# A change to a kernel

A Trainium2 kernel in raw Bass for eight cores. Each change is traced through the code before it is run; then its result is given, and at the end why.

## The inputs

From the reference program:

~~~python
kernel_name = 'mk_decoder_preln_d1_seqx_r4_e43b97'
~~~

The reference program's inputs, by name, type and shape, before any split over the cores:

~~~text
x: float32 [16, 112, 512]
ctx_2048: float32 [16, 375, 512]
mask_BxS2_ik0: int32 [16, 375]
L0_attn_Wq: float32 [512, 512]
L0_attn_Wk: float32 [512, 512]
L0_attn_Wv: float32 [512, 512]
L0_attn_Wo: float32 [512, 512]
L0_attn_Wdown: float32 [32, 32]
L0_attn_Wup: float32 [32, 32]
L0_xattn_Wq: float32 [512, 512]
L0_xattn_bq: float32 [512]
L0_xattn_Wk: float32 [512, 512]
L0_xattn_bk: float32 [512]
L0_xattn_Wv: float32 [512, 512]
L0_xattn_bv: float32 [512]
L0_xattn_Wo: float32 [512, 512]
L0_xattn_bo: float32 [512]
L0_xattn_ln_gamma: float32 [512]
L0_xattn_ln_beta: float32 [512]
L0_xattn_residual_scale: float32 []
L0_ffn_W1: float32 [2048, 512]
L0_ffn_W2: float32 [512, 2048]
L0_ffn_W3: float32 [2048, 512]
~~~

## The kernel

This version passes the check below. Parts that the changes do not touch are left out, as marked.

~~~python
import math
from contextlib import ExitStack
import concourse.bass as bass
from concourse import mybir
F32 = mybir.dt.float32
F32R = mybir.dt.float32r
I32 = mybir.dt.int32
ALU = mybir.AluOpType
ACT = mybir.ActivationFunctionType
AX_X = mybir.AxisListType.X
CORES = 8
B, T, D = 16, 112, 512
NB = B // CORES
S = 375
H, DH = 16, 32
F = 2048
P = 128
KC = D // P
HQ = P // DH
PT = NB * T
QT = HQ * T
KT = 3
KP = S // KT
SE = S + 1
EPS = 1e-5
SCALE = float(DH) ** -0.5
CLIP = 50.0
TOP, BOTTOM = math.exp(CLIP), math.exp(-CLIP)
HC = 256
CHUNKS = F // HC
FT = F // P
HSCALE = float(F) ** -0.5
W2T = 4
PIECES = FT // W2T
UNITS = NB * HQ
TILES = NB * KT
TS = 5
ITEMS = [(j, c) for j, chunks in ((0, range(TS)), (1, range(TS - 1)), (0, range(TS, CHUNKS)), (1, range(TS - 1, CHUNKS))) for c in chunks]
LEVELS = [(width, j, n) for block in range(2) for j in range(NB)
          for width, n in ((2, 2 * block), (2, 2 * block + 1), (4, block)) + ((8, 0),) * block]
QUADS = (0, 2, 1, 3)
SLOT = {"wv": 1, "ctx0": 2, "xk": 3, "ctx1": 4, "wo": 6, "xv": 5, "xo": 0, "f0": 1, "f1": 3, "f2": 6, "f3": 2, "f4": 7, "f5": 4,
        "f6": 5, "f7": 0, "g0": 1, "g1": 3, "g2": 6, "g3": 2}
SPLITS = list(SLOT)
PLAIN = ["wq", "wk", "xq"]
SLOTS = 8
FREE = {"xo": (("q_ready", 2), ("k_ready", 2)), "f0": (("v_ready", 2),), "f1": (("ck_ready", 8),), "f2": (("y1_ready", 2),),
        "f3": (("cv_ready", 3),), "f4": (("cq_ready", 2),), "f5": (("cv_ready", 6),), "f6": (("cv_ready", 6),),
        "f7": (("y2_ready", 2),), "g0": (("rows_ready", TS + 1),), "g1": (("rows_ready", TS + 2),),
        "g2": (("rows_ready", TS + 3),), "g3": (("rows_ready", TS + 4),)}
LATE_SPLITS = {2: (("f5", 0),), 3: (("f5", 1),), 4: (("f6", 0),), 5: (("f6", 1),), 6: (("f7", 0),), 7: (("f7", 1), ("g0", 0)),
               8: (("g0", 1),), 9: (("g1", 0), ("g1", 1)), 10: (("g2", 0), ("g2", 1)), 12: (("g3", 0),), 14: (("g3", 1),)}
ROW_PARTS = ("wo", "xo")
WARM = (15, 1, 3)
def split_count(name, half):
    return 2 * SPLITS.index(name) + half + 1
def level_count(width, j, n):
    return 2 * LEVELS.index((width, j, n)) + 2
def f32(ap):
    return ap.bitcast(F32)
def three_pass(pe, out, w, m, start, stop, **kind):
    pe.matmul(out, w[0], m[0], start=start, stop=False, **kind)
    pe.matmul(out, w[0], m[1], start=False, stop=False, **kind)
    return pe.matmul(out, w[1], m[0], start=False, stop=stop, **kind)
def both(pair, *index):
    return [part[index] for part in pair]
SEMS = ("zeroed padded ones_done consts_done ident_in diag_in had_in small_in wide_in bo_in "
        "stats_done aggr_done veps_done rstd_done xn_done xt_ready x32_done xt_hi_done xt_lo_done "
        "folds_ready folds_done split_hi split_lo "
        "k_ready ks_done q_ready qraw_done qf_ready qs_done v_ready v_done "
        "ck_ready ck_done cv_ready cv_done "
# ... lines 72 to 77 left out
def build(nc, dram):
    with ExitStack() as scope:
        home = {}
        cursor = [nc.sbuf_base]
        def sb(name, shape, dt=F32):
            home[name] = -(-cursor[0] // 32) * 32
            cursor[0] = home[name] + 4 * math.prod(shape[1:])
            return nc.alloc_sbuf_tensor_at(name, shape, dt, offset=home[name])
        def over(name, first, at, shape, dt=F32):
            return nc.alloc_sbuf_tensor_at(name, shape, dt, offset=home[first] + 4 * at)
        def sem(name):
            return scope.enter_context(nc.semaphore(name))
        s = {n: sem(n) for n in SEMS}
        x_in = [sem(f"x_in_{j}") for j in range(NB)]
        arrived = {(n, h): sem(f"in_{n}_{h}") for n in PLAIN + SPLITS for h in range(2)}
        slots = [[sb(f"slot{n}_{part}", [P, KC * D], F32R) for part in ("hi", "lo")] for n in range(SLOTS)]
        raw = [over(f"raw{n}", f"slot{n}_lo", 0, [P, KC * D]) for n in range(SLOTS)]
        plain = {"wq": raw[0], "wk": over("wk_plain", "slot0_hi", 0, [P, KC * D]), "xq": raw[7]}
        x = sb("x", [T, NB, D])
        xn = sb("xn", [T, NB, D])
        xt = [sb(f"xt_{part}", [P, KC, PT], F32R) for part in ("hi", "lo")]
# ... lines 99 to 117 left out
        x32 = stage[:, 6080:6080 + KC * PT].rearrange("p (c n) -> p c n", c=KC)
# ... lines 119 to 130 left out
        hid = [over("hid_hi", "stage", 2 * FT * PT, [P, FT, PT], F32R), over("hid_lo", "stage", FT * PT, [P, FT, PT], F32R)]
# ... lines 132 to 134 left out
        bank = [scope.enter_context(nc.psum_tensor(f"bank{n}", [P, 512], F32)) for n in range(8)]
        def out_bank(j, pair):
            return bank[4 + 2 * j + pair]
# ... lines 138 to 143 left out
        def halves(name, half):
            src = raw[SLOT[name]]
            if name[:3] == "ctx":
                r = slice(2 * half, 2 * half + 2)
                return [a[:, 0:KC * SE].rearrange("p (c s) -> p c s", c=KC)[:, r, 0:S] for a in [src] + slots[SLOT[name]]]
            r = slice(half * KC * D // 2, (half + 1) * KC * D // 2)
            return [a[:, r] for a in [src] + slots[SLOT[name]]]
        block = scope.enter_context(nc.Block())
        @block.sync
        def _(sp):
            def load(name, parts=range(2)):
                for sem_name, value in FREE.get(name, ()):
                    sp.wait_ge(s[sem_name], value)
                for half in parts:
                    if name in ROW_PARTS:
                        src = dram[name].rearrange("(h r) (m n) -> r h m n", h=HQ, m=KC)
                        dst = raw[SLOT[name]][:].rearrange("p (h n) -> p h n", h=HQ)
                        two = slice(2 * half, 2 * half + 2)
                        for mt in range(KC):
                            sp.dma_start(dst[DH * mt:DH * (mt + 1), two], src[:, two, mt]).then_inc(arrived[name, half], 16)
                    elif name[:3] == "ctx":
                        src = dram[name].rearrange("p (c s) -> p c s", c=KC)[:, 2 * half:2 * half + 2]
                        sp.dma_start(halves(name, half)[0], src).then_inc(arrived[name, half], 16)
                    else:
                        n = KC * D // 2
                        dst = (plain[name] if name in PLAIN else raw[SLOT[name]])[:, half * n:(half + 1) * n]
                        sp.dma_start(dst, dram[name][:, half * n:(half + 1) * n]).then_inc(arrived[name, half], 16)
            for j in range(NB):
                sp.dma_start(x[:, j], dram["x"][:, j]).then_inc(x_in[j], 16)
            turns = [(name, half) for name in ("wq", "wk", "wv", "ctx0", "xk") for half in range(2)]
            for n, (name, half) in enumerate(turns):
                if n >= 2:
                    sp.wait_ge(arrived[turns[n - 2]], 16)
                load(name, (half,))
            for dst, name in ((bq[:], "bq"), (bk[:], "bk"), (mask[:], "mask")):
                sp.dma_start(dst, dram[name]).then_inc(s["small_in"], 16)
            sp.dma_start(rs[:], dram["rs"].to_broadcast([P, 1])).then_inc(s["small_in"], 16)
            load("ctx1")
            load("wo")
            load("xv")
            sp.dma_start(bv[:], dram["bv"].to_broadcast([KP, D])).then_inc(s["wide_in"], 16)
            load("xq")
            load("xo")
            sp.dma_start(bo, dram["bo"].to_broadcast([T, D])).then_inc(s["bo_in"], 16)
            sp.dma_start(had[:], dram["had"]).then_inc(s["had_in"], 16)
            sp.dma_start(gamma[:], dram["gamma"].to_broadcast([T, D])).then_inc(s["wide_in"], 16)
            sp.dma_start(beta[:], dram["beta"].to_broadcast([T, D])).then_inc(s["wide_in"], 16)
            for name in SPLITS[SPLITS.index("f0"):]:
                load(name)
            for j in range(NB):
                sp.wait_ge(s["out_ready"], j + 1)
                sp.dma_start(dram["out"][j], x[:, j]).then_inc(s["out_done"], 16)
            sp.wait_ge(s["out_done"], 16 * NB)
        @block.gpsimd
        def _(pool):
            inverted = [0]
            def inverse_deviation(r, j):
                inverted[0] += 1
                pool.wait_ge(s["aggr_done"], NB * r + j + 1)
                pool.tensor_tensor(veps[:, j:j + 1], mv[:, j, 1:2], eps[0:T, j:j + 1], ALU.add).then_inc(s["veps_done"], 1)
                pool.wait_ge(s["veps_done"], inverted[0])
                pool.tensor_tensor(rstd[:, j:j + 1], veps[:, j:j + 1], minus_half[0:T, j:j + 1], ALU.pow).then_inc(s["rstd_done"], 1)
            def normalise(u):
                pool.wait_ge(s["rtotal_done"], u + 1)
                pool.tensor_tensor(e[:, u % 4], e[:, u % 4], rtotal[:, u % 2].unsqueeze(2).to_broadcast([T, KC, T]),
                                   ALU.mult).then_inc(s["norm_done"], 1)
            def delta_scale(j):
                pool.wait_ge(s["yaggr_done"], j + 1)
                pool.tensor_scalar(ysc[:, j, 0:1], ymv[:, j, 1:2], rs2[0:T], EPS, ALU.mult, ALU.add).then_inc(s["ysc_step"], 1)
                pool.wait_ge(s["ysc_step"], 2 * j + 1)
                pool.tensor_tensor(ysc[:, j, 1:2], ysc[:, j, 0:1], minus_half[0:T, 0:1], ALU.pow).then_inc(s["ysc_step"], 1)
            def add_beta(j):
                pool.tensor_tensor(x[:, j], x[:, j], beta[:], ALU.add).then_inc(s["xb_done"], 1)
            pool.memset(ones[:], 1.0).then_inc(s["ones_done"], 1)
            pool.memset(down_bd, 0.0).then_inc(s["zeroed"], 1)
            pool.memset(up_bd, 0.0).then_inc(s["zeroed"], 1)
            pool.memset(eps[:], EPS).then_inc(s["consts_done"], 1)
            pool.memset(minus_half[:], -0.5).then_inc(s["consts_done"], 1)
            for n in range(NB):
                for part in context(n):
                    pool.memset(f32(part[:, :, S:SE]), 0.0).then_inc(s["padded"], 1)
            pool.wait_ge(s["consts_done"], 2)
            for j in range(NB):
                inverse_deviation(0, j)
            for u in range(UNITS):
                normalise(u)
            pool.wait_ge(s["wide_in"], 48)
            pool.wait_ge(s["rs_step"], 2)
            pool.tensor_scalar(gamma[:], gamma[:], rs[0:T], None, ALU.mult).then_inc(s["gamma_done"], 1)
            for j in range(NB):
                inverse_deviation(1, j)
            for j in range(NB):
                pool.wait_ge(s["xn_done"], NB + j + 1)
                add_beta(j)
            for j in range(NB):
                delta_scale(j)
                inverse_deviation(2, j)
        @block.tensor
        def _(pe):
            def split_ready(name, half=None):
                pe.wait_ge(s["split_lo"], split_count(name, 1 if half is None else half))
            def multiply_ones(times):
                for _ in range(times):
                    pe.matmul(bank[4][0:T, 0:T], ones[:], ones[:], start=True, stop=True)
            def transpose_x(r, j, out):
                pe.wait_ge(s["xn_done"], NB * r + j + 1)
                for c in range(KC):
                    last = pe.transpose(out[:, c * T:(c + 1) * T], xn[:, j, c * P:(c + 1) * P], ident[0:T, 0:T])
                last.then_inc(s["xt_ready"], 1)
            def project_plain(name, mts, out, ready):
                w = plain[name][:].rearrange("p (c d) -> p c d", c=KC)
                for c in range(KC):
                    if mts[0] == 0 and c % 2 == 0:
                        pe.wait_ge(arrived[name, c // 2], 16)
                    for o, mt in enumerate(mts):
                        last = pe.matmul(out[o // 2][:, o % 2 * PT:(o % 2 + 1) * PT], w[:, c, mt * P:(mt + 1) * P], x32[:, c],
                                         start=c == 0 and o % 2 == 0, stop=c == KC - 1, skip_group_check=True)
                        if c == KC - 1 and o % 2:
                            last.then_inc(s[ready], 1)
            def cross_query(j, out):
                w = plain["xq"][:].rearrange("p (c d) -> p c d", c=KC)
                for half in range(2):
                    pe.wait_ge(arrived["xq", half], 16)
                for mt in range(KC):
                    for c in range(KC):
                        last = pe.matmul(out[:, mt * T:(mt + 1) * T], w[:, c, mt * P:(mt + 1) * P], x32[:, c, j * T:(j + 1) * T],
                                         start=c == 0, stop=c == KC - 1)
                last.then_inc(s["cq_ready"], 1)
            def rows(name, j, out):
                w = weight(name)
                for c in range(KC):
                    last = three_pass(pe, out, both(xt, slice(None), c, slice(j * T, (j + 1) * T)), both(w, slice(None), c), c == 0, c == KC - 1)
                return last
            def context_keys(n, mt):
                w, ctx, out = weight("xk"), context(n), bank[4 + mt % 2]
                for c in range(KC):
                    last = three_pass(pe, out[:, 0:SE], both(w, slice(None), c, slice(mt * P, (mt + 1) * P)),
                                      both(ctx, slice(None), c), c == 0, c == KC - 1)
                last.then_inc(s["ck_ready"], 1)
            def context_values(n, kt, out):
                w, ctx = weight("xv"), context(n)
                for c in range(KC):
                    last = three_pass(pe, out[0:KP, :], both(ctx, slice(None), c, slice(kt * KP, (kt + 1) * KP)),
                                      both(w, slice(None), c), c == 0, c == KC - 1)
                last.then_inc(s["cv_ready"], 1)
# ... lines 289 to 312 left out
            def fold_outputs(j):
                pe.wait_ge(s["oraw_done"], j + 1)
                pe.matmul(bank[6 + j][:, 0:QT], fold_v[:], oraw[:, j], start=True, stop=True).then_inc(s["of_ready"], 1)
            def self_output(j, out):
                split_ready("wo")
                pe.wait_ge(s["ot_lo_done"], j + 1)
                rows("wo", j, out[0:T, :]).then_inc(s["y1_ready"], 1)
            def cross_scores(n):
                j, kt = n // KT, n % KT
                for mt in range(KC):
                    for h in range(HQ):
                        if mt == 0 and n:
                            pe.wait_ge(s["cexp_done"], HQ * (n - 1) + h + 1)
                        r = slice(DH * h, DH * (h + 1))
                        last = pe.matmul(bank[h][0:KP, mt * T:(mt + 1) * T], k2[r, j, mt, kt * KP:(kt + 1) * KP],
                                         q2[r, mt, j * T:(j + 1) * T], start=True, stop=True)
                        if mt == KC - 1:
                            last.then_inc(s["cs_ready"], 1)
            def cross_attend(n):
                j, kt = n // KT, n % KT
                for h in range(HQ):
                    out = out_bank(j, h // 2)
                    pe.wait_ge(s["clip_done"], HQ * n + h + 1)
                    for sums in range(2):
                        at = (2 * sums + h % 2) * T
                        for mt in range(KC):
                            head = mt * HQ + h
                            w = ones[:, 0:DH] if sums else v2[:, j, kt, head * DH:(head + 1) * DH]
                            last = pe.matmul(out[DH * mt:DH * (mt + 1), at:at + T], w, e2[:, n % 2, h, mt * T:(mt + 1) * T],
                                             start=kt == 0 and at == 0, stop=kt == KT - 1, skip_group_check=True)
                last.then_inc(s["cav_ready"], 1)
# ... lines 344 to 363 left out
            def turn(p):
                pe.wait_ge(s["rhf_done"], p + 1)
                if p >= 2:
                    pe.wait_ge(s["near_step"], 2 * (p - 1))
                for t in range(2):
                    last = pe.transpose(bank[4 + p % 2][:, t * T:(t + 1) * T], rows_h[:, p % 2, t * P:(t + 1) * P], ident[0:T, 0:T])
                last.then_inc(s["turned"], 1)
            def hadamard(p):
                pe.wait_ge(s["ht_done"], p + 1)
                pe.matmul(bank[4 + p % 2][:, PT:2 * PT], had[:], ht[:, p % 2], start=True, stop=True).then_inc(s["hd_ready"], 1)
            def down(j, quad, parts=range(4)):
                pe.wait_ge(s["hid_lo_done"], KC * j + QUADS.index(quad) + 1)
                for f in (4 * quad + part for part in parts):
                    group, t = f // 8, f % 8
                    name = f"g{t // 2}"
                    split_ready(name, group)
                    at = group * 2 * D + t % 2 * D
                    last = three_pass(pe, bank[6 + j][0:T, :], both(hid, slice(None), f, slice(j * T, (j + 1) * T)),
                                      [part[:, at:at + D] for part in slots[SLOT[name]]], f == 0, f == FT - 1)
                if quad == QUADS[-1]:
                    last.then_inc(s["y3_ready"], 1)
            pe.wait_ge(s["ones_done"], 1)
            multiply_ones(WARM[0])
            pe.wait_ge(s["ident_in"], 16)
            for j in range(NB):
                transpose_x(0, j, bank[6 + j])
                multiply_ones(WARM[1 + j])
            pe.wait_ge(s["x32_done"], 2)
            project_plain("wq", (0, 1, 2, 3), (bank[2], bank[3]), "q_ready")
            pe.wait_ge(s["diag_in"], 16 * 2 * HQ)
            pe.matmul(bank[5][:, 0:P], down_bd, down_bd, start=True, stop=True)
            pe.matmul(bank[5][:, P:2 * P], down_bd, up_bd, start=True, stop=True).then_inc(s["folds_ready"], 1)
            project_plain("wk", (0, 1), (bank[0],), "k_ready")
            pe.wait_ge(s["folds_done"], 2)
            for half in range(2):
                pe.wait_ge(s["qraw_done"], half + 1)
                pe.matmul(bank[6 + half][:, 0:2 * PT], fold_q[:], qraw[:, 2 * half:2 * half + 2].rearrange("p c n -> p (c n)"),
                          start=True, stop=True).then_inc(s["qf_ready"], 1)
            project_plain("wk", (2, 3), (bank[1],), "k_ready")
            split_ready("wv")
            pe.wait_ge(s["xt_lo_done"], 2)
            rows("wv", 0, bank[4][0:T, :]).then_inc(s["v_ready"], 1)
            pe.wait_ge(s["ks_done"], 2)
            pe.wait_ge(s["qs_done"], 2)
            scores(range(HQ))
            rows("wv", 1, bank[5][0:T, :]).then_inc(s["v_ready"], 1)
            pe.wait_ge(s["padded"], 2 * NB)
            split_ready("xk")
# ... lines 412 to 415 left out
            for u in range(UNITS):
# ... lines 417 to 424 left out
                else:
                    pe.wait_ge(*((s["ck_done"], 8) if u == 6 else (s["x1_done"], 1)))
                    context_values(0, u - 6, bank[5 - u % 2])
                attend(u)
# ... lines 429 to 437 left out
            context_values(0, 2, bank[5])
            fold_outputs(1)
            pe.wait_ge(s["cv_done"], 2)
            pe.wait_ge(s["x32_done"], 3)
            cross_query(0, bank[4])
            self_output(1, bank[6])
            pe.wait_ge(s["pt_done"], UNITS)
# ... lines 445 to 452 left out
            context_values(1, 1, bank[7])
            cross_scores(2)
            cross_attend(1)
            pe.wait_ge(s["x32_done"], 4)
            cross_query(1, bank[6])
            cross_attend(2)
            pe.wait_ge(s["cv_done"], 5)
# ... lines 460 to 470 left out
            pe.wait_ge(s["cexp_done"], HQ * TILES)
            pe.wait_ge(s["xt_lo_done"], 3)
            pe.wait_ge(s["had_in"], 16)
            for p in range(len(ITEMS)):
                if p == TS - 1:
                    transpose_x(2, 1, out_bank(1, 1))
                if p == TS:
                    pe.wait_ge(s["xt_lo_done"], 4)
                up_rows(p, range(2))
                if p >= 2:
# ... lines 481 to 487 left out
                if p >= 2:
                    hadamard(p - 1)
            last = len(ITEMS) - 1
            down(0, QUADS[0], (0, 1))
            turn(last)
            down(0, QUADS[0], (2, 3))
            hadamard(last)
            for quad in QUADS[1:]:
                down(0, quad)
            for quad in QUADS:
                down(1, quad)
        @block.scalar
        def _(act):
            def split_hi(name, half):
                src, hi, _ = halves(name, half)
                act.wait_ge(arrived[name, half], 16 * KC if name in ROW_PARTS else 16)
                act.activation(hi, src, ACT.Copy).then_inc(s["split_hi"], 1)
            def own_x_hi(j):
                act.wait_ge(s["x32_done"], j + 1)
                act.activation(xt[0][:, :, j * T:(j + 1) * T], x32[:, :, j * T:(j + 1) * T], ACT.Copy).then_inc(s["xt_hi_done"], 1)
            def raw_queries(half):
                act.wait_ge(s["q_ready"], half + 1)
                act.activation(qraw[:, 2 * half:2 * half + 2].rearrange("p c n -> p (c n)"), bank[2 + half][:, 0:2 * PT],
                               ACT.Copy).then_inc(s["qraw_done"], 1)
            def own_keys(half):
                act.wait_ge(s["k_ready"], half + 1)
                act.activation(ks[:, 2 * half:2 * half + 2].rearrange("p c n -> p (c n)"), bank[half][:, 0:2 * PT],
                               ACT.Copy).then_inc(s["ks_done"], 1)
            def own_queries(half):
                act.wait_ge(s["qf_ready"], half + 1)
                act.activation(qs[:, 2 * half:2 * half + 2].rearrange("p c n -> p (c n)"), bank[6 + half][:, 0:2 * PT],
                               ACT.Copy).then_inc(s["qs_done"], 1)
            def own_values(j):
                act.wait_ge(s["v_ready"], j + 1)
                act.activation(v[:, j], bank[4 + j][0:T, :], ACT.Copy).then_inc(s["v_done"], 1)
            def context_keys(i):
                n, mt = i // KC, i % KC
                act.wait_ge(s["ck_ready"], i + 1)
                act.activation(k2[:, n, mt], bank[4 + mt % 2][:, 0:SE], ACT.Identity, bias=bk[:, mt:mt + 1]).then_inc(s["ck_done"], 1)
            def exp(u):
                act.wait_ge(s["sub_done"], u + 1)
                act.activation(e[:, u % 4], e[:, u % 4], ACT.Exp, scale=SCALE).then_inc(s["exp_done"], 1)
# ... lines 530 to 545 left out
            def cross_query(j, src):
                act.wait_ge(s["cq_ready"], j + 1)
                for mt in range(KC):
                    last = act.activation(q2[:, mt, j * T:(j + 1) * T], src[:, mt * T:(mt + 1) * T], ACT.Identity, bias=bq[:, mt:mt + 1])
                last.then_inc(s["q2_done"], 1)
# ... lines 551 to 568 left out
            def rows_gate(p):
                act.wait_ge(s["rows_ready"], p + 1)
                if p >= 2:
                    act.wait_ge(s["rhf_done"], p - 1)
                act.activation(gs[:, p % 2], bank[p % 4][0:T, 0:HC], ACT.Silu).then_inc(s["rsilu_done"], 1)
            def turned(p):
                act.wait_ge(s["turned"], p + 1)
                if p >= 2:
                    act.wait_ge(s["hd_ready"], p - 1)
                act.activation(ht[:, p % 2], bank[4 + p % 2][:, 0:PT], ACT.Copy).then_inc(s["ht_done"], 1)
            def odd(p):
                j, c = ITEMS[p]
                act.wait_ge(s["hd_ready"], p + 1)
                act.activation(fly[1][:, 2 * c + 1, j * T:(j + 1) * T], bank[4 + p % 2][:, PT + T:2 * PT], ACT.Copy).then_inc(s["odd_done"], 1)
            def hidden_hi(j):
                act.wait_ge(s["fly_step"], level_count(8, j, 0))
                for quad in QUADS:
                    part = slice(4 * quad, 4 * quad + 4), slice(j * T, (j + 1) * T)
                    act.activation(hid[0][:, part[0], part[1]], fly[1][:, part[0], part[1]], ACT.Copy).then_inc(s["hid_hi_done"], 1)
            act.dma_start(ident[:], dram["ident"]).then_inc(s["ident_in"], 16)
            act.wait_ge(s["zeroed"], 2)
            for g in range(HQ):
                r = slice(DH * g, DH * g + DH)
                act.dma_start(down_bd[r, r], dram["wdown_t"]).then_inc(s["diag_in"], 16)
                act.dma_start(up_bd[r, r], dram["wup"]).then_inc(s["diag_in"], 16)
            for j in range(NB):
                own_x_hi(j)
            raw_queries(0)
            split_hi("wv", 0)
            raw_queries(1)
            split_hi("wv", 1)
            split_hi("ctx0", 0)
            own_keys(0)
            own_queries(0)
            own_queries(1)
            split_hi("ctx0", 1)
            own_keys(1)
            split_hi("xk", 0)
            split_hi("xk", 1)
            own_values(0)
            exp(0)
            exp(1)
            own_values(1)
            split_hi("ctx1", 0)
            act.wait_ge(s["small_in"], 64)
            context_keys(0)
# ... lines 615 to 667 left out
            for p in range(len(ITEMS)):
# ... lines 669 to 676 left out
                    turned(0)
                if p >= 2:
                    odd(p - 1)
                if p == 13:
                    hidden_hi(0)
                for name, half in LATE_SPLITS.get(p, ()):
                    split_hi(name, half)
# ... lines 684 to 687 left out
        def _(dve):
            def split_lo(name, half):
                src, hi, lo = halves(name, half)
                dve.wait_ge(s["split_hi"], split_count(name, half))
                dve.tensor_tensor(lo, src, f32(hi), ALU.subtract).then_inc(s["split_lo"], 1)
            def statistics(r, j):
                n = NB * r + j
                dve.bn_stats(st[:, j], x[:, j]).then_inc(s["stats_done"], 1)
                dve.wait_ge(s["stats_done"], n + 1)
                dve.memset(fence[:], 0.0)
                dve.bn_aggr(mv[:, j], st[:, j]).then_inc(s["aggr_done"], 1)
            def apply(r, j):
                dve.wait_ge(s["rstd_done"], NB * r + j + 1)
                dve.tensor_scalar(xn[:, j], x[:, j], mv[:, j, 0:1], rstd[:, j:j + 1], ALU.subtract, ALU.mult).then_inc(s["xn_done"], 1)
            def own_x(j):
                dve.wait_ge(s["xt_ready"], j + 1)
                dve.tensor_copy(x32[:, :, j * T:(j + 1) * T], bank[6 + j][:, 0:QT].rearrange("p (c t) -> p c t", c=KC)).then_inc(s["x32_done"], 1)
            def own_x_lo(j):
                dve.wait_ge(s["xt_hi_done"], j + 1)
                dve.tensor_tensor(xt[1][:, :, j * T:(j + 1) * T], x32[:, :, j * T:(j + 1) * T], f32(xt[0][:, :, j * T:(j + 1) * T]),
                                  ALU.subtract).then_inc(s["xt_lo_done"], 1)
            def x_lo(j):
                dve.wait_ge(s["xt_hi_done"], NB + j + 1)
                dve.tensor_tensor(xt[1][:, :, j * T:(j + 1) * T], out_bank(j, 1)[:, 0:QT].rearrange("p (c t) -> p c t", c=KC),
                                  f32(xt[0][:, :, j * T:(j + 1) * T]), ALU.subtract).then_inc(s["xt_lo_done"], 1)
            def context_values(i, src):
                dve.wait_ge(s["cv_ready"], i + 1)
                dve.tensor_tensor(v2[:, i // KT, i % KT], src[0:KP, :], bv[:], ALU.add).then_inc(s["cv_done"], 1)
            def from_maximum(u):
                scores = bank[u % HQ][0:T, 0:QT].rearrange("t (c k) -> t c k", c=KC)
# ... lines 718 to 720 left out
                if u >= 4:
                    dve.wait_ge(s["pt_ready"], u - 3)
                dve.tensor_tensor(e[:, u % 4], scores, mx[:, u % 2].unsqueeze(2).to_broadcast([T, KC, T]), ALU.subtract).then_inc(s["sub_done"], 1)
            def invert_total(u):
                dve.wait_ge(s["exp_done"], u + 1)
# ... lines 726 to 780 left out
            def near(p):
                j, c = ITEMS[p]
                a, b = bank[4 + p % 2][:, PT:PT + T], fly[1][:, 2 * c + 1, j * T:(j + 1) * T]
                dve.wait_ge(s["odd_done"], p + 1)
                dve.tensor_tensor(fly[0][:, 2 * c, j * T:(j + 1) * T], a, b, ALU.add).then_inc(s["near_step"], 1)
                dve.tensor_tensor(fly[0][:, 2 * c + 1, j * T:(j + 1) * T], a, b, ALU.subtract).then_inc(s["near_step"], 1)
            def level(width, j, n):
                before = LEVELS.index((width, j, n))
                f = slice(2 * width * n, 2 * width * (n + 1))
                src, dst = (fly[i][:, f, j * T:(j + 1) * T].rearrange("p (two s) t -> p two s t", two=2) for i in ((0, 1) if width != 4 else (1, 0)))
                if width == 2:
                    dve.wait_ge(s["near_step"], 2 * ITEMS.index((j, 2 * n + 1)) + 2)
                if before:
                    dve.wait_ge(s["fly_step"], 2 * before)
                dve.tensor_tensor(dst[:, 0], src[:, 0], src[:, 1], ALU.add).then_inc(s["fly_step"], 1)
                dve.tensor_tensor(dst[:, 1], src[:, 0], src[:, 1], ALU.subtract).then_inc(s["fly_step"], 1)
            def flies(p):
                near(p)
                j, c = ITEMS[p]
                if c % 2:
                    level(2, j, c // 2)
                if c % 4 == 3:
                    level(4, j, c // 4)
                if c == CHUNKS - 1:
                    level(8, j, 0)
            def hidden_lo(j):
                for i, quad in enumerate(QUADS):
                    part = slice(4 * quad, 4 * quad + 4), slice(j * T, (j + 1) * T)
                    dve.wait_ge(s["hid_hi_done"], KC * j + i + 1)
                    dve.tensor_tensor(hid[1][:, part[0], part[1]], fly[1][:, part[0], part[1]], f32(hid[0][:, part[0], part[1]]),
                                      ALU.subtract).then_inc(s["hid_lo_done"], 1)
            def add_ffn(j):
                dve.wait_ge(s["y3_ready"], j + 1)
                dve.tensor_tensor(x[:, j], bank[6 + j][0:T, :], x[:, j], ALU.add).then_inc(s["out_ready"], 1)
            for j in range(NB):
                dve.wait_ge(x_in[j], 16)
                statistics(0, j)
            for j in range(NB):
                apply(0, j)
            for j in range(NB):
                own_x(j)
            for j in range(NB):
                own_x_lo(j)
            dve.wait_ge(s["folds_ready"], 1)
            dve.tensor_copy(fold_q[:], bank[5][:, 0:P]).then_inc(s["folds_done"], 1)
            dve.tensor_copy(fold_v[:], bank[5][:, P:2 * P]).then_inc(s["folds_done"], 1)
# ... lines 827 to 917 left out
            for p in range(2, len(ITEMS)):
# ... lines 919 to 921 left out
                if p == 2:
                    flies(0)
                    apply(2, 1)
                if p == 14:
                    hidden_lo(0)
                flies(p - 1)
                for name, half in LATE_SPLITS.get(p, ()):
                    split_lo(name, half)
            flies(len(ITEMS) - 1)
            hidden_lo(1)
            for j in range(NB):
                add_ffn(j)
def layouts(i):
    import numpy as np
    def stationary(w):
        return w.T.reshape(KC, P, D).transpose(1, 0, 2).reshape(P, KC * D)
    def column(v):
        return v.reshape(KC, P).T
    def hidden(w):
        return w.T.reshape(KC, P, CHUNKS, HC).transpose(2, 1, 0, 3).reshape(CHUNKS, P, KC * HC)
    h = np.ones((1, 1), np.float32)
    while h.shape[0] < P:
        h = np.block([[h, h], [h, -h]])
    w1, w3 = hidden(i["L0_ffn_W1"]), hidden(i["L0_ffn_W3"])
    w2 = i["L0_ffn_W2"].T.reshape(2, PIECES, W2T // 2, P, D).transpose(1, 3, 0, 2, 4).reshape(PIECES, P, W2T * D)
    shared = {
        "wq": stationary(i["L0_attn_Wq"]), "wk": stationary(i["L0_attn_Wk"]), "wv": stationary(i["L0_attn_Wv"]),
        "wo": stationary(i["L0_attn_Wo"]), "wdown_t": i["L0_attn_Wdown"].T, "wup": i["L0_attn_Wup"],
        "xq": stationary(i["L0_xattn_Wq"]), "xk": stationary(i["L0_xattn_Wk"]), "xv": stationary(i["L0_xattn_Wv"]),
        "xo": stationary(i["L0_xattn_Wo"]), "bq": column(i["L0_xattn_bq"]), "bk": column(i["L0_xattn_bk"]),
        "bv": i["L0_xattn_bv"].reshape(1, D), "bo": i["L0_xattn_bo"].reshape(1, D), "gamma": i["L0_xattn_ln_gamma"].reshape(1, D),
        "beta": i["L0_xattn_ln_beta"].reshape(1, D), "rs": i["L0_xattn_residual_scale"].reshape(1, 1),
        "ident": np.eye(P, dtype=np.float32), "had": h,
    }
    for c in range(CHUNKS):
        shared[f"f{c}"] = np.concatenate([w1[c], w3[c]], axis=1)
    for p in range(PIECES):
        shared[f"g{p}"] = w2[p]
    cores = []
    for core in range(CORES):
        r = slice(core * NB, (core + 1) * NB)
        own = {"x": i["x"][r].transpose(1, 0, 2), "mask": i["mask_BxS2_ik0"][r].reshape(NB, KT, KP).transpose(2, 0, 1).reshape(KP, NB * KT)}
        for n in range(NB):
            own[f"ctx{n}"] = i["ctx_2048"][core * NB + n].T.reshape(KC, P, S).transpose(1, 0, 2).reshape(P, KC * S)
        cores.append({"in_" + n: np.ascontiguousarray(a) for n, a in {**shared, **own}.items()})
    return cores
def kernel(**inputs):
# ... lines 969 to 973 left out
    dram = {n[3:]: nc.dram_tensor(n, a.shape, mybir.dt.from_np(a.dtype), kind="ExternalInput").ap() for n, a in cores[0].items()}
    dram["out"] = nc.dram_tensor("out", (NB, T, D), F32, kind="ExternalOutput").ap()
# ... lines 976 to 979 left out
~~~

## The check

Each version is built for the chip and then run in the instruction-level simulator with its race detector on. The run must end, and the outputs must be finite and agree with the reference within bounds. A version can fail by a data race, a semaphore race, a deadlock, NaN or inf, wrong values, a read of memory that it has not written, or a refusal by the build. The simulator fills memory that was never written with NaN and refuses most reads of bytes that still belong to an earlier tile.

## Change 1, to the kernel above

~~~diff
--- before.py
+++ after.py
@@ -39,17 +39,16 @@
 LEVELS = [(width, j, n) for block in range(2) for j in range(NB)
           for width, n in ((2, 2 * block), (2, 2 * block + 1), (4, block)) + ((8, 0),) * block]
 QUADS = (0, 2, 1, 3)
-SLOT = {"wv": 1, "ctx0": 2, "xk": 3, "ctx1": 4, "wo": 6, "xv": 5, "xo": 0, "f0": 1, "f1": 3, "f2": 6, "f3": 2, "f4": 7, "f5": 4,
+SLOT = {"wk": 7, "wv": 1, "ctx0": 2, "xk": 3, "ctx1": 4, "wo": 6, "xv": 5, "xo": 0, "f0": 1, "f1": 3, "f2": 6, "f3": 2, "f4": 7, "f5": 4,
         "f6": 5, "f7": 0, "g0": 1, "g1": 3, "g2": 6, "g3": 2}
 SPLITS = list(SLOT)
-PLAIN = ["wq", "wk", "xq"]
 SLOTS = 8
-FREE = {"xo": (("q_ready", 2), ("k_ready", 2)), "f0": (("v_ready", 2),), "f1": (("ck_ready", 8),), "f2": (("y1_ready", 2),),
+FREE = {"xq": (("k_ready", 2),), "xo": (("q_ready", 2),), "f0": (("v_ready", 2),), "f1": (("ck_ready", 8),), "f2": (("y1_ready", 2),),
         "f3": (("cv_ready", 3),), "f4": (("cq_ready", 2),), "f5": (("cv_ready", 6),), "f6": (("cv_ready", 6),),
         "f7": (("y2_ready", 2),), "g0": (("rows_ready", TS + 1),), "g1": (("rows_ready", TS + 2),),
         "g2": (("rows_ready", TS + 3),), "g3": (("rows_ready", TS + 4),)}
 LATE_SPLITS = {2: (("f5", 0),), 3: (("f5", 1),), 4: (("f6", 0),), 5: (("f6", 1),), 6: (("f7", 0),), 7: (("f7", 1), ("g0", 0)),
-               8: (("g0", 1),), 9: (("g1", 0), ("g1", 1)), 10: (("g2", 0), ("g2", 1)), 12: (("g3", 0),), 14: (("g3", 1),)}
+               8: (("g0", 1),), 9: (("g1", 0), ("g1", 1)), 10: (("g2", 0),), 11: (("g2", 1),), 12: (("g3", 0),), 14: (("g3", 1),)}
 ROW_PARTS = ("wo", "xo")
 WARM = (15, 1, 3)
 def split_count(name, half):
@@ -65,7 +64,7 @@
 def both(pair, *index):
     return [part[index] for part in pair]
 SEMS = ("zeroed padded ones_done consts_done ident_in diag_in had_in small_in wide_in bo_in "
-        "stats_done aggr_done veps_done rstd_done xn_done xt_ready x32_done xt_hi_done xt_lo_done "
+        "stats_done aggr_done veps_done rstd_done xn_done xt_ready x32_done wq_hi wq_lo xt_hi_done xt_lo_done "
         "folds_ready folds_done split_hi split_lo "
         "k_ready ks_done q_ready qraw_done qf_ready qs_done v_ready v_done "
         "ck_ready ck_done cv_ready cv_done "
@@ -89,10 +88,11 @@
             return scope.enter_context(nc.semaphore(name))
         s = {n: sem(n) for n in SEMS}
         x_in = [sem(f"x_in_{j}") for j in range(NB)]
-        arrived = {(n, h): sem(f"in_{n}_{h}") for n in PLAIN + SPLITS for h in range(2)}
+        arrived = {(n, h): sem(f"in_{n}_{h}") for n in SPLITS + ["xq"] for h in range(2)}
+        wq_in = [sem(f"in_wq_{c}") for c in range(KC)]
         slots = [[sb(f"slot{n}_{part}", [P, KC * D], F32R) for part in ("hi", "lo")] for n in range(SLOTS)]
         raw = [over(f"raw{n}", f"slot{n}_lo", 0, [P, KC * D]) for n in range(SLOTS)]
-        plain = {"wq": raw[0], "wk": over("wk_plain", "slot0_hi", 0, [P, KC * D]), "xq": raw[7]}
+        xq = raw[7][:].rearrange("p (c d) -> p c d", c=KC)
         x = sb("x", [T, NB, D])
         xn = sb("xn", [T, NB, D])
         xt = [sb(f"xt_{part}", [P, KC, PT], F32R) for part in ("hi", "lo")]
@@ -166,14 +166,17 @@
                         sp.dma_start(halves(name, half)[0], src).then_inc(arrived[name, half], 16)
                     else:
                         n = KC * D // 2
-                        dst = (plain[name] if name in PLAIN else raw[SLOT[name]])[:, half * n:(half + 1) * n]
+                        dst = raw[7 if name == "xq" else SLOT[name]][:, half * n:(half + 1) * n]
                         sp.dma_start(dst, dram[name][:, half * n:(half + 1) * n]).then_inc(arrived[name, half], 16)
             for j in range(NB):
                 sp.dma_start(x[:, j], dram["x"][:, j]).then_inc(x_in[j], 16)
-            turns = [(name, half) for name in ("wq", "wk", "wv", "ctx0", "xk") for half in range(2)]
+            for c in range(KC):
+                if c:
+                    sp.wait_ge(x_in[0] if c == 1 else x_in[1] if c == 2 else wq_in[0], 16)
+                sp.dma_start(raw[0][:, c * D:(c + 1) * D], dram["wq"][:, c * D:(c + 1) * D]).then_inc(wq_in[c], 16)
+            turns = [(name, half) for name in ("wk", "wv", "ctx0", "xk") for half in range(2)]
             for n, (name, half) in enumerate(turns):
-                if n >= 2:
-                    sp.wait_ge(arrived[turns[n - 2]], 16)
+                sp.wait_ge(wq_in[n + 1] if n < 3 else arrived[turns[n - 3]], 16)
                 load(name, (half,))
             for dst, name in ((bq[:], "bq"), (bk[:], "bk"), (mask[:], "mask")):
                 sp.dma_start(dst, dram[name]).then_inc(s["small_in"], 16)
@@ -190,10 +193,10 @@
             sp.dma_start(beta[:], dram["beta"].to_broadcast([T, D])).then_inc(s["wide_in"], 16)
             for name in SPLITS[SPLITS.index("f0"):]:
                 load(name)
-            for j in range(NB):
-                sp.wait_ge(s["out_ready"], j + 1)
-                sp.dma_start(dram["out"][j], x[:, j]).then_inc(s["out_done"], 16)
-            sp.wait_ge(s["out_done"], 16 * NB)
+            for n, (j, d) in enumerate(((0, slice(0, D)), (1, slice(0, HC)), (1, slice(HC, D)))):
+                sp.wait_ge(s["out_ready"], n + 1)
+                sp.dma_start(dram["out"][j][:, d], x[:, j, d]).then_inc(s["out_done"], 16)
+            sp.wait_ge(s["out_done"], 16 * 3)
         @block.gpsimd
         def _(pool):
             inverted = [0]
@@ -250,23 +253,30 @@
                 for c in range(KC):
                     last = pe.transpose(out[:, c * T:(c + 1) * T], xn[:, j, c * P:(c + 1) * P], ident[0:T, 0:T])
                 last.then_inc(s["xt_ready"], 1)
-            def project_plain(name, mts, out, ready):
-                w = plain[name][:].rearrange("p (c d) -> p c d", c=KC)
+            def project(name, mts, out, ready):
+                w = [part[:].rearrange("p (c d) -> p c d", c=KC) for part in slots[0 if name == "wq" else SLOT[name]]]
                 for c in range(KC):
-                    if mts[0] == 0 and c % 2 == 0:
-                        pe.wait_ge(arrived[name, c // 2], 16)
-                    for o, mt in enumerate(mts):
-                        last = pe.matmul(out[o // 2][:, o % 2 * PT:(o % 2 + 1) * PT], w[:, c, mt * P:(mt + 1) * P], x32[:, c],
-                                         start=c == 0 and o % 2 == 0, stop=c == KC - 1, skip_group_check=True)
-                        if c == KC - 1 and o % 2:
-                            last.then_inc(s[ready], 1)
+                    if name == "wq":
+                        pe.wait_ge(s["wq_lo"], c + 1)
+                    elif mts[0] == 0 and c % 2 == 0:
+                        split_ready(name, c // 2)
+                    for low in range(2):
+                        if name == "wq" and c == 0:
+                            pe.wait_ge(s["xt_lo_done" if low else "xt_hi_done"], NB)
+                        for o, mt in enumerate(mts):
+                            at, m = out[o // 2][:, o % 2 * PT:(o % 2 + 1) * PT], slice(mt * P, (mt + 1) * P)
+                            first, done = c == 0 and low == 0 and o % 2 == 0, c == KC - 1 and low == 1
+                            last = pe.matmul(at, w[0][:, c, m], xt[low][:, c], start=first, stop=done, skip_group_check=True)
+                            if not low:
+                                pe.matmul(at, w[1][:, c, m], xt[0][:, c], start=False, stop=False, skip_group_check=True)
+                            if done and o % 2:
+                                last.then_inc(s[ready], 1)
             def cross_query(j, out):
-                w = plain["xq"][:].rearrange("p (c d) -> p c d", c=KC)
                 for half in range(2):
                     pe.wait_ge(arrived["xq", half], 16)
                 for mt in range(KC):
                     for c in range(KC):
-                        last = pe.matmul(out[:, mt * T:(mt + 1) * T], w[:, c, mt * P:(mt + 1) * P], x32[:, c, j * T:(j + 1) * T],
+                        last = pe.matmul(out[:, mt * T:(mt + 1) * T], xq[:, c, mt * P:(mt + 1) * P], x32[:, c, j * T:(j + 1) * T],
                                          start=c == 0, stop=c == KC - 1)
                 last.then_inc(s["cq_ready"], 1)
             def rows(name, j, out):
@@ -371,15 +381,16 @@
             def hadamard(p):
                 pe.wait_ge(s["ht_done"], p + 1)
                 pe.matmul(bank[4 + p % 2][:, PT:2 * PT], had[:], ht[:, p % 2], start=True, stop=True).then_inc(s["hd_ready"], 1)
-            def down(j, quad, parts=range(4)):
+            def down(j, quad, out, parts=range(4), d=slice(0, D), alone=False):
                 pe.wait_ge(s["hid_lo_done"], KC * j + QUADS.index(quad) + 1)
                 for f in (4 * quad + part for part in parts):
                     group, t = f // 8, f % 8
                     name = f"g{t // 2}"
                     split_ready(name, group)
                     at = group * 2 * D + t % 2 * D
-                    last = three_pass(pe, bank[6 + j][0:T, :], both(hid, slice(None), f, slice(j * T, (j + 1) * T)),
-                                      [part[:, at:at + D] for part in slots[SLOT[name]]], f == 0, f == FT - 1)
+                    last = three_pass(pe, out[0:T, d], both(hid, slice(None), f, slice(j * T, (j + 1) * T)),
+                                      [part[:, at + d.start:at + d.stop] for part in slots[SLOT[name]]], f == 0 or alone and f % 4 == 0, f == FT - 1,
+                                      skip_group_check=True)
                 if quad == QUADS[-1]:
                     last.then_inc(s["y3_ready"], 1)
             pe.wait_ge(s["ones_done"], 1)
@@ -388,20 +399,18 @@
             for j in range(NB):
                 transpose_x(0, j, bank[6 + j])
                 multiply_ones(WARM[1 + j])
-            pe.wait_ge(s["x32_done"], 2)
-            project_plain("wq", (0, 1, 2, 3), (bank[2], bank[3]), "q_ready")
+            project("wq", (0, 1, 2, 3), (bank[2], bank[3]), "q_ready")
             pe.wait_ge(s["diag_in"], 16 * 2 * HQ)
             pe.matmul(bank[5][:, 0:P], down_bd, down_bd, start=True, stop=True)
             pe.matmul(bank[5][:, P:2 * P], down_bd, up_bd, start=True, stop=True).then_inc(s["folds_ready"], 1)
-            project_plain("wk", (0, 1), (bank[0],), "k_ready")
+            project("wk", (0, 1), (bank[0],), "k_ready")
             pe.wait_ge(s["folds_done"], 2)
             for half in range(2):
                 pe.wait_ge(s["qraw_done"], half + 1)
                 pe.matmul(bank[6 + half][:, 0:2 * PT], fold_q[:], qraw[:, 2 * half:2 * half + 2].rearrange("p c n -> p (c n)"),
                           start=True, stop=True).then_inc(s["qf_ready"], 1)
-            project_plain("wk", (2, 3), (bank[1],), "k_ready")
+            project("wk", (2, 3), (bank[1],), "k_ready")
             split_ready("wv")
-            pe.wait_ge(s["xt_lo_done"], 2)
             rows("wv", 0, bank[4][0:T, :]).then_inc(s["v_ready"], 1)
             pe.wait_ge(s["ks_done"], 2)
             pe.wait_ge(s["qs_done"], 2)
@@ -438,7 +447,7 @@
             context_values(0, 2, bank[5])
             fold_outputs(1)
             pe.wait_ge(s["cv_done"], 2)
-            pe.wait_ge(s["x32_done"], 3)
+            pe.wait_ge(s["x32_done"], 1)
             cross_query(0, bank[4])
             self_output(1, bank[6])
             pe.wait_ge(s["pt_done"], UNITS)
@@ -453,7 +462,7 @@
             context_values(1, 1, bank[7])
             cross_scores(2)
             cross_attend(1)
-            pe.wait_ge(s["x32_done"], 4)
+            pe.wait_ge(s["x32_done"], 2)
             cross_query(1, bank[6])
             cross_attend(2)
             pe.wait_ge(s["cv_done"], 5)
@@ -488,14 +497,16 @@
                 if p >= 2:
                     hadamard(p - 1)
             last = len(ITEMS) - 1
-            down(0, QUADS[0], (0, 1))
+            down(0, QUADS[0], bank[6], (0, 1))
             turn(last)
-            down(0, QUADS[0], (2, 3))
+            down(0, QUADS[0], bank[6], (2, 3))
             hadamard(last)
             for quad in QUADS[1:]:
-                down(0, quad)
-            for quad in QUADS:
-                down(1, quad)
+                down(0, quad, bank[6])
+            for quad in QUADS[:-1]:
+                down(1, quad, bank[7])
+            down(1, QUADS[-1], bank[7], d=slice(0, HC))
+            down(1, QUADS[-1], bank[4], d=slice(HC, D), alone=True)
         @block.scalar
         def _(act):
             def split_hi(name, half):
@@ -503,8 +514,12 @@
                 act.wait_ge(arrived[name, half], 16 * KC if name in ROW_PARTS else 16)
                 act.activation(hi, src, ACT.Copy).then_inc(s["split_hi"], 1)
             def own_x_hi(j):
-                act.wait_ge(s["x32_done"], j + 1)
-                act.activation(xt[0][:, :, j * T:(j + 1) * T], x32[:, :, j * T:(j + 1) * T], ACT.Copy).then_inc(s["xt_hi_done"], 1)
+                act.wait_ge(s["xt_ready"], j + 1)
+                act.activation(xt[0][:, :, j * T:(j + 1) * T], bank[6 + j][:, 0:QT].rearrange("p (c t) -> p c t", c=KC),
+                               ACT.Copy).then_inc(s["xt_hi_done"], 1)
+            def query_weight_hi(c):
+                act.wait_ge(wq_in[c], 16)
+                act.activation(slots[0][0][:, c * D:(c + 1) * D], raw[0][:, c * D:(c + 1) * D], ACT.Copy).then_inc(s["wq_hi"], 1)
             def raw_queries(half):
                 act.wait_ge(s["q_ready"], half + 1)
                 act.activation(qraw[:, 2 * half:2 * half + 2].rearrange("p c n -> p (c n)"), bank[2 + half][:, 0:2 * PT],
@@ -591,24 +606,30 @@
                 r = slice(DH * g, DH * g + DH)
                 act.dma_start(down_bd[r, r], dram["wdown_t"]).then_inc(s["diag_in"], 16)
                 act.dma_start(up_bd[r, r], dram["wup"]).then_inc(s["diag_in"], 16)
-            for j in range(NB):
-                own_x_hi(j)
+            query_weight_hi(0)
+            own_x_hi(0)
+            own_x_hi(1)
+            query_weight_hi(1)
+            query_weight_hi(2)
+            query_weight_hi(3)
+            split_hi("wk", 0)
+            split_hi("wk", 1)
             raw_queries(0)
+            raw_queries(1)
             split_hi("wv", 0)
-            raw_queries(1)
-            split_hi("wv", 1)
-            split_hi("ctx0", 0)
             own_keys(0)
             own_queries(0)
             own_queries(1)
+            split_hi("wv", 1)
+            own_keys(1)
+            split_hi("ctx0", 0)
             split_hi("ctx0", 1)
-            own_keys(1)
+            own_values(0)
             split_hi("xk", 0)
             split_hi("xk", 1)
-            own_values(0)
+            own_values(1)
             exp(0)
             exp(1)
-            own_values(1)
             split_hi("ctx1", 0)
             act.wait_ge(s["small_in"], 64)
             context_keys(0)
@@ -677,7 +698,7 @@
                     turned(0)
                 if p >= 2:
                     odd(p - 1)
-                if p == 13:
+                if p == 14:
                     hidden_hi(0)
                 for name, half in LATE_SPLITS.get(p, ()):
                     split_hi(name, half)
@@ -699,13 +720,14 @@
             def apply(r, j):
                 dve.wait_ge(s["rstd_done"], NB * r + j + 1)
                 dve.tensor_scalar(xn[:, j], x[:, j], mv[:, j, 0:1], rstd[:, j:j + 1], ALU.subtract, ALU.mult).then_inc(s["xn_done"], 1)
-            def own_x(j):
-                dve.wait_ge(s["xt_ready"], j + 1)
-                dve.tensor_copy(x32[:, :, j * T:(j + 1) * T], bank[6 + j][:, 0:QT].rearrange("p (c t) -> p c t", c=KC)).then_inc(s["x32_done"], 1)
             def own_x_lo(j):
                 dve.wait_ge(s["xt_hi_done"], j + 1)
-                dve.tensor_tensor(xt[1][:, :, j * T:(j + 1) * T], x32[:, :, j * T:(j + 1) * T], f32(xt[0][:, :, j * T:(j + 1) * T]),
-                                  ALU.subtract).then_inc(s["xt_lo_done"], 1)
+                dve.tensor_tensor(xt[1][:, :, j * T:(j + 1) * T], bank[6 + j][:, 0:QT].rearrange("p (c t) -> p c t", c=KC),
+                                  f32(xt[0][:, :, j * T:(j + 1) * T]), ALU.subtract).then_inc(s["xt_lo_done"], 1)
+            def query_weight_lo(c):
+                dve.wait_ge(s["wq_hi"], c + 1)
+                dve.tensor_tensor(slots[0][1][:, c * D:(c + 1) * D], raw[0][:, c * D:(c + 1) * D], f32(slots[0][0][:, c * D:(c + 1) * D]),
+                                  ALU.subtract).then_inc(s["wq_lo"], 1)
             def x_lo(j):
                 dve.wait_ge(s["xt_hi_done"], NB + j + 1)
                 dve.tensor_tensor(xt[1][:, :, j * T:(j + 1) * T], out_bank(j, 1)[:, 0:QT].rearrange("p (c t) -> p c t", c=KC),
@@ -801,26 +823,29 @@
                     level(2, j, c // 2)
                 if c % 4 == 3:
                     level(4, j, c // 4)
-                if c == CHUNKS - 1:
-                    level(8, j, 0)
-            def hidden_lo(j):
-                for i, quad in enumerate(QUADS):
+            def hidden_lo(j, parts=range(4)):
+                for i in parts:
+                    quad = QUADS[i]
                     part = slice(4 * quad, 4 * quad + 4), slice(j * T, (j + 1) * T)
                     dve.wait_ge(s["hid_hi_done"], KC * j + i + 1)
                     dve.tensor_tensor(hid[1][:, part[0], part[1]], fly[1][:, part[0], part[1]], f32(hid[0][:, part[0], part[1]]),
                                       ALU.subtract).then_inc(s["hid_lo_done"], 1)
-            def add_ffn(j):
-                dve.wait_ge(s["y3_ready"], j + 1)
-                dve.tensor_tensor(x[:, j], bank[6 + j][0:T, :], x[:, j], ALU.add).then_inc(s["out_ready"], 1)
+            def add_ffn(j, src, count, d):
+                dve.wait_ge(s["y3_ready"], count)
+                dve.tensor_tensor(x[:, j, d], src[0:T, d], x[:, j, d], ALU.add).then_inc(s["out_ready"], 1)
             for j in range(NB):
                 dve.wait_ge(x_in[j], 16)
                 statistics(0, j)
             for j in range(NB):
                 apply(0, j)
-            for j in range(NB):
-                own_x(j)
-            for j in range(NB):
-                own_x_lo(j)
+            query_weight_lo(0)
+            own_x_lo(0)
+            own_x_lo(1)
+            query_weight_lo(1)
+            query_weight_lo(2)
+            query_weight_lo(3)
+            split_lo("wk", 0)
+            split_lo("wk", 1)
             dve.wait_ge(s["folds_ready"], 1)
             dve.tensor_copy(fold_q[:], bank[5][:, 0:P]).then_inc(s["folds_done"], 1)
             dve.tensor_copy(fold_v[:], bank[5][:, P:2 * P]).then_inc(s["folds_done"], 1)
@@ -922,15 +947,21 @@
                 if p == 2:
                     flies(0)
                     apply(2, 1)
+                flies(p - 1)
+                if p == 13:
+                    level(8, 0, 0)
                 if p == 14:
-                    hidden_lo(0)
-                flies(p - 1)
+                    hidden_lo(0, range(2))
                 for name, half in LATE_SPLITS.get(p, ()):
                     split_lo(name, half)
+            hidden_lo(0, range(2, 4))
             flies(len(ITEMS) - 1)
+            level(8, 1, 0)
             hidden_lo(1)
-            for j in range(NB):
-                add_ffn(j)
+            add_ffn(0, bank[6], 1, slice(0, D))
+            add_ffn(1, bank[7], 2, slice(0, D))
+            dve.wait_ge(s["out_ready"], 2)
+            add_ffn(1, bank[4], 3, slice(HC, D))
 def layouts(i):
     import numpy as np
     def stationary(w):
~~~

### Trace

1. Diff, in order.
   - Tables: `wk` enters `SLOT` (slot 7) as the first split; `PLAIN` goes; `xq` waits `k_ready` 2, `xo` only `q_ready` 2; `("g2", 1)` moves to p=11.
   - Semaphores: `wq_hi`, `wq_lo` and four `wq_in`.
   - Buffers: `wk_plain` goes; `xq` is raw[7].
   - sync: wq in four pieces, a window of three loads, three output DMAs.
   - tensor: `project` in three passes, `down` with `out`, `d`, `alone`, `x32_done` targets 3, 4 to 1, 2.
   - scalar: `own_x_hi` from PSUM, `query_weight_hi`, a new order, `hidden_hi(0)` at p=14.
   - vector: `own_x` goes, `query_weight_lo` comes, `level(8, ...)` and `hidden_lo` move, `add_ffn` splits.

2. Split counts. `SPLITS.index("wk")` is 0, so wk owns 1 and 2, wv 3 and 4, ctx0 5 and 6, xk 7 and 8, ctx1 from 9. ACT issues wk0, wk1, wv0, wv1, ctx0 0, ctx0 1, xk0, xk1, ctx1 0, which is exactly that order. DVE begins with wk0, wk1. In the late table the order g2 0 (p=10), g2 1 (p=11), g3 0 (p=12), g3 1 (p=14) keeps the count monotonic on both engines.

3. sync loads. wq piece 1 waits `x_in[0]`, piece 2 `x_in[1]`, piece 3 `wq_in[0]`. Turns n=0,1,2 wait `wq_in[1..3]`; n=3 waits `arrived[wk,0]`; n=7 (xk, 1) waits `arrived` of turn 4. Every one is issued earlier. Can xq's wait on `k_ready` 2 stall the queue for ever? Loads before it include wq, wk, wv, and of the loads `k_ready` needs only wq, wk, x, and from the ACT queue ident and the folds' data. No cycle.

4. Slot lifetimes. wk arrives in raw[7] (slot7_lo), ACT writes slot7_hi, DVE writes slot7_lo in place after `split_hi`. PE reads both until the second `k_ready`. The xq DMA over raw[7] waits for that value, and the Trainium skill states that matmuls complete in program order, so the second increment covers all wk reads. Slot 0 holds wq; xo waits `q_ready` 2, the last wq matmul. f4 in slot 7 waits `cq_ready` 2, which covers xq. All closed.

5. wq split. `query_weight_hi(c)` waits `wq_in[c]` and writes slot0_hi; `query_weight_lo(c)` waits `wq_hi` c+1 and overwrites raw[0] with raw minus hi at the same elements and type width. PE waits `wq_lo` c+1, which follows `wq_hi`. Each count is produced by one engine in order c=0..3.

6. Own x from banks 6 and 7. `own_x_hi(j)` waits `xt_ready` j+1 and reads bank 6+j; `own_x_lo(j)` waits `xt_hi_done` j+1 before reading the same bank, so ACT and DVE do not share it. Could ACT on bank 7 meet DVE on bank 6? Those banks differ. While ACT reads bank 6, PE transposes into bank 7 and warms bank 4. PE's next write of bank 6 is the `fold_q` matmul, after its wait `xt_lo_done` NB inside `project("wq")`. Both readers are finished.

7. `project("wq")`, c=0. After `wq_lo` 1 and `xt_hi_done` 2, o=0 writes bank 2 columns 0:224 with start, then adds w lo times x hi. o=1 writes 224:448 without start: the bits are clear from the start of o=0, so it overwrites. o=2 starts bank 3. The low pass waits `xt_lo_done` 2 and adds w hi times x lo. At c=3, low=1, o=1 and o=3 raise `q_ready` to 1 and 2. c=1..3 only add. wk uses banks 0 and 1 likewise, with `split_ready` at c=0 and 2 of the first call; the second call, mts (2,3), follows those waits. Operands are F32R tiles in SBUF, 224 columns, output within one bank.

8. Early ACT order: is there a cycle? `own_keys(0)` needs wk splits, issued earlier. `own_queries` need `folds_done`, whose DVE copies need `folds_ready`, after wq. `wv` half 1 follows `own_queries(1)`; PE asks for it only after the wk matmuls. `own_keys(1)` precedes ctx0; its `k_ready` 2 needs no ctx0. `own_values(0)` needs `v_ready` 1, hence wv's lo split. `own_values(1)` needs `scores(range(HQ))`, with ks and qs ready, and `rows("wv", 1)`; exp(0) is not printed as a need. The DVE's middle order and `scores` are left out; nothing printed closes a loop.

9. x32. After the change, does anyone read it before a write? The former round-0 readers, `project_plain` and `own_x_hi`, no longer use it. `cross_query(j)` waits for `x32_done` 1 and 2 where it waited 3 and 4; the two removed increments account for the difference. The round-1 writers are in lines left out, so their exact text is not judged.

10. Butterfly levels. `LEVELS` places (8,0,0) at index 9 and (2,1,2) at 10. ITEMS: p=9..11 are j=0, c=5..7; p=12..15 are j=1, c=4..7. At loop p=12 `flies(11)` does indices 7 and 8. At p=13 `flies(12)` (c=4) has no level, then `level(8, 0, 0)` waits `fly_step` 18 and ends at 20. At p=14 `flies(13)` does index 10, waiting 20. The tail does 11, 12, then `level(8, 1, 0)` at 13. Counts stay aligned.

11. Hidden split. ACT at p=14 issues `odd(13)`, then `hidden_hi(0)` waiting 20, reached by DVE at p=13, which needs only `odd(12)`. DVE at p=14 runs `flies(13)` then two `hidden_lo` parts, then the g3 split; the other two come after the loop, before `flies(15)`. PE meets hid_lo 1 in `down(0, 0, ...)`, then `turn(15)`; `hadamard(15)` lets `flies(15)` run. No wait points backwards. If hid_lo overlays a fly buffer, its j=0 columns are still written after level 8 of j=0.

12. `down` on core row 1. Quads 0, 2, 1 accumulate all 512 columns of bank 7 from f=0. Quad 3 adds f=12..15 to columns 0:256 there, then to bank 4 columns 256:512 with start at f=12. `y3_ready` goes 1, 2, 3. Does bank 4 still have readers? Its last are `odd(14)` and `near(14)`; PE has waited hid_lo 8, which follows `hidden_hi(1)` and `level(8, 1, 0)`, hence `near_step` beyond p=14. Closed.

13. Partial sum. At `y3_ready` 2, DVE adds all of bank 7, columns 256:512 holding three quads, without their stop flag. The Trainium skill states that `last_mm` has no observable effect and that a synchronised mid-group read is allowed; `skip_group_check=True` is on every such matmul. PE is then in bank 4, not 7.

14. Output. The second add on x[:,1,256:512] waits `out_ready` 2, which closes the same-engine read-after-write that the skill warns about. The sync DMA at `out_ready` 2 reads columns 0:256 only; the remainder waits 3. `out_done` ends at 48. Three quads plus the fourth give the full sum, and bank 4 columns 256:512 match `src[0:T, d]`.

15. Weighing. No fault was found. The riskiest new access is the DVE read of bank 7 and the later update of x's upper half beside the output DMA; `y3_ready` 2 with PE then in bank 4 closes the first, and `dve.wait_ge(s["out_ready"], 2)` and the split column slices close the second. Remaining doubt lies in omitted DVE and `x32_done` lines. The forecast is a pass.

Verdict before the run: it passes the check (chance of passing: 89 in 100).

### Result

The version passed the check. It also gave the right result on a Trainium2 chip.

## Why change 1 passed

A near version failed with a data race:

~~~text
PsumBankConflict: PSUM bank conflict (core 0): DVE READ(bank7) and the earlier PE WRITE(bank7) both use PSUM bank 7, partitions 0-31, and nothing orders them: the earlier instruction is PE instruction #1151 and engine DVE is only synchronized with PE instructions through #1139.
Prior Instruction I-1719 :  PE Matmult out=[dt.float32@bank7_set+256:[[512, 112], [1, 256]]] in=[dt.float32r@slot2_hi_53_set+1792:[[2048, 128], [1, 256]], dt.float32r@hid_lo_108_set+3472:[[3584, 128], [1, 112]]] start_tensor_calc=False stop_tensor_calc=True tile_size=(128, 128) tile_position=(0, 0)  update:S[y3_ready]++1
[cut]
~~~

From that version to this one:

~~~diff
--- before.py
+++ after.py
@@ -382,5 +382,5 @@
                 pe.wait_ge(s["ht_done"], p + 1)
                 pe.matmul(bank[4 + p % 2][:, PT:2 * PT], had[:], ht[:, p % 2], start=True, stop=True).then_inc(s["hd_ready"], 1)
-            def down(j, quad, parts=range(4), d=slice(0, D)):
+            def down(j, quad, out, parts=range(4), d=slice(0, D), alone=False):
                 pe.wait_ge(s["hid_lo_done"], KC * j + QUADS.index(quad) + 1)
                 for f in (4 * quad + part for part in parts):
@@ -389,6 +389,6 @@
                     split_ready(name, group)
                     at = group * 2 * D + t % 2 * D
-                    last = three_pass(pe, bank[6 + j][0:T, d], both(hid, slice(None), f, slice(j * T, (j + 1) * T)),
-                                      [part[:, at + d.start:at + d.stop] for part in slots[SLOT[name]]], f == 0, f == FT - 1,
+                    last = three_pass(pe, out[0:T, d], both(hid, slice(None), f, slice(j * T, (j + 1) * T)),
+                                      [part[:, at + d.start:at + d.stop] for part in slots[SLOT[name]]], f == 0 or alone and f % 4 == 0, f == FT - 1,
                                       skip_group_check=True)
                 if quad == QUADS[-1]:
@@ -498,14 +498,14 @@
                     hadamard(p - 1)
             last = len(ITEMS) - 1
-            down(0, QUADS[0], (0, 1))
+            down(0, QUADS[0], bank[6], (0, 1))
             turn(last)
-            down(0, QUADS[0], (2, 3))
+            down(0, QUADS[0], bank[6], (2, 3))
             hadamard(last)
             for quad in QUADS[1:]:
-                down(0, quad)
+                down(0, quad, bank[6])
             for quad in QUADS[:-1]:
-                down(1, quad)
-            for half in range(2):
-                down(1, QUADS[-1], d=slice(half * HC, (half + 1) * HC))
+                down(1, quad, bank[7])
+            down(1, QUADS[-1], bank[7], d=slice(0, HC))
+            down(1, QUADS[-1], bank[4], d=slice(HC, D), alone=True)
         @block.scalar
         def _(act):
@@ -831,7 +831,7 @@
                     dve.tensor_tensor(hid[1][:, part[0], part[1]], fly[1][:, part[0], part[1]], f32(hid[0][:, part[0], part[1]]),
                                       ALU.subtract).then_inc(s["hid_lo_done"], 1)
-            def add_ffn(j, count, d):
+            def add_ffn(j, src, count, d):
                 dve.wait_ge(s["y3_ready"], count)
-                dve.tensor_tensor(x[:, j, d], bank[6 + j][0:T, d], x[:, j, d], ALU.add).then_inc(s["out_ready"], 1)
+                dve.tensor_tensor(x[:, j, d], src[0:T, d], x[:, j, d], ALU.add).then_inc(s["out_ready"], 1)
             for j in range(NB):
                 dve.wait_ge(x_in[j], 16)
@@ -959,7 +959,8 @@
             level(8, 1, 0)
             hidden_lo(1)
-            add_ffn(0, 1, slice(0, D))
-            for half in range(2):
-                add_ffn(1, half + 2, slice(half * HC, (half + 1) * HC))
+            add_ffn(0, bank[6], 1, slice(0, D))
+            add_ffn(1, bank[7], 2, slice(0, D))
+            dve.wait_ge(s["out_ready"], 2)
+            add_ffn(1, bank[4], 3, slice(HC, D))
 def layouts(i):
     import numpy as np
~~~

The change could most easily have broken at the split of the last `down` for row 1. Once the first column half is finished, DVE reads that half while PE is still producing the other.

The near version kept both halves in `bank[6 + j]`, which is bank 7. Its message names the pair: a DVE read of bank 7, and PE instruction #1151, a matmul into `bank7_set+256` that carries `update:S[y3_ready]++1`. DVE was synchronized with PE only through #1139. Twelve matmuls (four f, three passes) separate the two, the whole second half. So DVE, released by the first half's `y3_ready`, read columns 0:256 while PE wrote columns 256:512. The columns are disjoint but the bank is shared, and the PSUM skill page says that two engines collide per bank and quadrant, disjoint columns included.

Here `down(1, QUADS[-1], bank[4], d=slice(HC, D), alone=True)` sends the second half to bank 4, so PE has left bank 7 when `y3_ready` reaches 2. `alone` gives f=12 its start flag there. `add_ffn(1, bank[7], 2, slice(0, D))` adds the three quads left in columns 256:512 of bank 7, and `add_ffn(1, bank[4], 3, slice(HC, D))` adds the fourth, after `dve.wait_ge(s["out_ready"], 2)`.

The trace in hindsight. The forecast was right. Steps 12 and 13 decided it: the last half goes to bank 4, and "PE is then in bank 4, not 7". Step 14 closed the update of `x` by its `out_ready` wait.

Step 9's list of former round-0 readers of x32 leaves out `own_x_lo`, which the diff also moves from x32 to the bank, so its conclusion stands.

Steps 8 and 9 rested on left-out lines (the DVE middle order, `scores`, the later writers of x32). The pass settles those doubts for the simulator, and the chip run gave the right result.

To carry over. When an accumulation is split by columns so that one engine can read a finished part early, check that the remaining matmuls write another PSUM bank; disjoint columns of one bank still collide.
